# A change to a kernel

A Trainium2 kernel in raw Bass. Each change is traced through the code before it is run; then its result is given, and at the end why.

## The inputs

From the reference program:

~~~python
kernel_name = 'mk_gnn_resnorm_d1_gnn_r32_c59dbb'
_drawn_inputs = setup_inputs
def setup_inputs(seed: int=0):
    np.random.seed(seed)
    _w = jnp.asarray
    def _rec_inputs():
        import jax
        import jax.numpy as jnp
        _gk = jax.random.key(seed)
        x = -0.0003713 + 1 * jax.random.normal(jax.random.fold_in(_gk, 1), (3125, 256), jnp.float32)
        src = jax.random.randint(jax.random.fold_in(_gk, 2), (50000,), 0, 3125, jnp.int32)
        dst = jax.random.randint(jax.random.fold_in(_gk, 3), (50000,), 0, 3125, jnp.int32)
        _o = jnp.argsort(dst, stable=True)
        src = src[_o]
        dst = dst[_o]
        edge_type_8 = jax.random.randint(jax.random.fold_in(_gk, 12), (50000,), 0, 8, jnp.int32)
        return (x, src, dst, edge_type_8)
    x, src, dst, edge_type_8 = _rec_inputs()
    def _L0_gnn_setup():
        import jax, jax.numpy as jnp
        import numpy as np
        N, E = (50000, 25000)
        IN = HID = OUT = 256
        K = 3
        def _gcn_norm(edge_index, num_nodes):
            row, col = (edge_index[0], edge_index[1])
            deg = jax.ops.segment_sum(jnp.ones((edge_index.shape[1],), jnp.float32), col, num_segments=num_nodes)
            dis = jnp.where(deg > 0, jax.lax.rsqrt(jnp.maximum(deg, 1.0)), 0.0)
            return dis[row] * dis[col]
        def _tagconv(x, src, dst, norm, W, b):
            out = x @ W[0]
            h = x
            for k in range(1, K + 1):
                msg = norm[:, None] * h[src]
                h = jax.ops.segment_sum(msg, dst, num_segments=x.shape[0])
                out = out + h @ W[k]
            return out + b
        key = jax.random.key(seed)
        ks = jax.random.split(key, 9)
        s = 0.02
        return {'x': jax.random.normal(ks[0], (N, IN), dtype=jnp.float32), 'edge_index': jax.random.randint(ks[1], (2, E), 0, N, dtype=jnp.int32), 'edge_type': jax.random.randint(ks[2], (E,), 0, 8, dtype=jnp.int32), 'W1': jax.random.normal(ks[3], (K + 1, IN, HID), dtype=jnp.float32) * s, 'b1': jnp.zeros((HID,), dtype=jnp.float32), 'W2': jax.random.normal(ks[4], (K + 1, HID, HID), dtype=jnp.float32) * s, 'b2': jnp.zeros((HID,), dtype=jnp.float32), 'W3': jax.random.normal(ks[5], (K + 1, HID, OUT), dtype=jnp.float32) * s, 'b3': jnp.zeros((OUT,), dtype=jnp.float32)}
    _L0_gnn_all = _L0_gnn_setup()
    _L0_gnn_in = {k: v for k, v in _L0_gnn_all.items() if k in ('W1', 'b1', 'W2', 'b2', 'W3', 'b3')}
    del _L0_gnn_all
    return {'x': x, 'src': src, 'dst': dst, 'edge_type_8': edge_type_8, 'L0_gnn_W1': _L0_gnn_in['W1'], 'L0_gnn_b1': _L0_gnn_in['b1'], 'L0_gnn_W2': _L0_gnn_in['W2'], 'L0_gnn_b2': _L0_gnn_in['b2'], 'L0_gnn_W3': _L0_gnn_in['W3'], 'L0_gnn_b3': _L0_gnn_in['b3']}
def setup_inputs(seed=0):
    import zlib
    import numpy as np
    out = dict(_drawn_inputs(seed))
    spreads = {'L0_gnn_b1': (0.0, 0.544), 'L0_gnn_b2': (0.0, 0.1), 'L0_gnn_b3': (0.0, 0.1)}
    factors = {'L0_gnn_W1': 3.608}
    for name, (base, spread) in spreads.items():
        noise = np.random.default_rng([zlib.crc32(name.encode()), seed]).standard_normal(out[name].shape)
        drawn = base * np.exp(spread * noise) if base else spread * noise
        out[name] = jnp.asarray(drawn.astype(out[name].dtype))
    for name, factor in factors.items():
        out[name] = (out[name] * factor).astype(out[name].dtype)
    return out
~~~

## The kernel

This version passes the check below. Parts that the changes do not touch are left out, as marked.

~~~python
from contextlib import ExitStack
import concourse.bass as bass
from concourse import mybir
P = 128
N = 3125
E = 50000
F = 256
NT = 25
NP = NT * P
TAIL = N - (NT - 1) * P
EVEN = TAIL // 16 * 16
WIN = 128
# ... lines 13 to 16 left out
TD = 19
ND = TD * P
DENSE = [*range(TD), NT - 1]
# ... lines 20 to 28 left out
QW = 5
# ... lines 30 to 32 left out
GV = 5
PG = 2
PW = PG * GV
PF = PW - 1
NPAIR = -(-(N - ND) // (PG * GH))
NE = NPAIR * PW
NR = NE + NTB
NHOP = 2 * (NT - 1 - TD)
NGA = NHOP * PF
NST = GV * (NT - TD)
# ... lines 43 to 52 stand in the diff
HV = HN + 1
KQ = 2
QB = 2 * QW + 1
MID = (GD - 1) / 2
VALID = MID * MID + 0.5
KEYS = NT * GD
BV = 8
NB = -(-NW // BV)
NO = 3
CST = 22
# ... lines 63 to 72 stand in the diff
KEYED = {("V", 0, 3, 5): 0, ("V", 0, 3, 15): 1}
BEHIND_V = {3: (0, 1), 5: (2, 3), 6: (4, 5), 7: (6,), 19: (7,), 21: (8,), 23: (9,), 24: (10,)}
SECOND = 11
MARKS = {("V", 0, 3, 1): 3, ("V", 0, 3, 3): 5, ("V", 0, 3, 5): 7, ("V", 0, 3, 9): 9, ("V", 0, 3, 18): 11, ("V", 0, 3, 22): 13}
SPLITS = {("V", 0, 3, 8): 3, ("V", 0, 3, 11): 4, ("V", 0, 3, 14): 5}
PAIRED = (6, 6, 2, 2)
MID_D, MID_G, LEAD = 8, 14, 16
NW1 = 6
AQ = (0, 1, 2)
VL = 2
# ... lines 83 to 105 left out
def dense(L, k):
    return DENSE[:TD] if (L, k) in LONG else DENSE
def sequence(L, k):
    most, last = [*range(NST - GV)], [*range(NST - GV, NST)]
    if (L, k) == (0, 2):
        return most[:2 * GV] + last + most[2 * GV:]
    return last + most if (L, k) in LONG else most
def schedule():
    out = [("P", 0, 3, t) for t in range(NT)]
    for L in range(3):
        for k in (2, 1, 0):
            done, at, turned, fresh = [], 0, 0, []
            steps = FIRST if (L, k) == (0, 2) else LONGER if (L, k) in LONG else LAST if (L, k) == (2, 0) else STEPS
            for i, t in enumerate(dense(L, k)):
                if L == 0:
                    if i + 1 < len(dense(L, k)):
                        out.append(("S", 0, k, dense(L, k)[i + 1]))
                    elif k > 0:
                        out.append(("S", 0, k - 1, DENSE[0]))
                    out += [("S", 0, k, tile_of(st)) for st in sequence(L, k)[at:steps.get(i, at)] if st % GV == 0]
                out.append(("P", L, k, t))
                if k == 0 and L < 2:
                    out += [("P", L + 1, 3, c) for c in fresh]
                    fresh = done[turned:]
                    out += [("T", L + 1, c) for c in fresh]
                    turned = len(done)
                done.append(t)
                for s in sequence(L, k)[at:steps.get(i, at)]:
                    out.append(("G", L, k, s))
                    if last_step(s):
                        out.append(("P", L, k, tile_of(s)))
                        done.append(tile_of(s))
                at = steps.get(i, at)
        if L < 2:
            out += [("P", L + 1, 3, c) for c in fresh]
            out += [(*what, c) for what in (("T", L + 1), ("P", L + 1, 3)) for c in done[turned:]]
    return out
def by_queue(L, t):
    return L > 0 and t not in (TD - 1, NT - 2)
def tile_of(s):
    return TD + s // GV
def last_step(s):
    return s % GV == GV - 1
def window(g, v):
    return g * GV + (v if g % PG == 0 else (v + 1) % GV)
def fetches(s):
    v, g = s % GV, P // GH * (s // GV)
    q = P // GH if tile_of(s) < NT - 1 else PG
    d = PF * (g // PG) + q * v
    if v < GV - 1:
        return [(d + j, window(g + j, v)) for j in range(q)]
    return [(d + j, window(g + PG * j, v)) for j in range(q // PG)]
def multiplied(s):
    v, g = s % GV, P // GH * (s // GV)
    q = P // GH if tile_of(s) < NT - 1 else PG
    share = PG if last_step(s) else 1
    d = PF * (g // PG) + q * v
    return [(d + j // share, window(g + j, v)) for j in range(q)]
def fetched(L, k):
    hops = [(a, b) for a in range(3) for b in (2, 1, 0)]
# ... lines 166 to 182 stand in the diff
    region = A8[:, :, :].rearrange("p a b -> p (a b)")
    at = [0]
    def take(n, dt=F32):
        v = region[:, at[0]:at[0] + 4 * n].bitcast(dt)
        at[0] += 4 * n
        return v
    gTs = take(2 * NP).rearrange("p (c n) -> p c n", c=2)
    Wf = take(2048).rearrange("p (c k n) -> p c k n", c=2, k=4)
    iot = take(PT * P)
    oh = take(PT * P)
# ... lines 193 to 201 left out
    def op(name, fn, inc=1):
        line.append((name, fn, inc))
    def loop(fns, lp):
        line.append(("loop", fns, lp))
    def opened(e):
        e.sem_inc(S["s_ld"], 1)
        e.sem_inc(S["s_turn"], 1)
    op("sp", opened, 0)
# ... lines 210 to 219 left out
    DG = bank[7]
    op("pe", lambda e: e.matmul(DG[:, 0:NT], oh[:, 0:P], oh[:, 0:NT], start=True, stop=False, skip_group_check=True))
# ... lines 222 to 227 left out
    def deg_pe(e, i, n0):
        e.wait_ge(S["s_lp"], i + n0 + 1)
        e.matmul(DG[:, 0:NT], oh[:, 0:P], oh[:, P:P + NT], start=False, stop=False,
                 skip_group_check=True).then_inc(S["s_ld"], 1)
# ... lines 232 to 245 left out
    def turned(t):
        for c in range(2):
            op("pe", lambda e, c=c: e.transpose(bank[6][:, c * P:(c + 1) * P], gt[:, c * P:(c + 1) * P],
                                                identf[:, :]))
        op("dve", lambda e: e.tensor_copy(gTs[:, :, t * P:(t + 1) * P],
                                          bank[6][:, 0:F].rearrange("p (c m) -> p c m", c=2)))
    def project(L, k, t, acc, first):
        for c in range(2):
            op("pe", lambda e, c=c: e.matmul(acc, gTs[:, c, t * P:(t + 1) * P], Wf[:, c, k, :],
                                             start=(first and c == 0), stop=False, skip_group_check=True))
    def v_out(t, acc, b):
        op("dve", lambda e: e.tensor_scalar(wt, acc, cst[:, 0, t:t + 1], None, ALU.mult))
        op("sp", lambda e: e.dma_start(vd[b][t * P:(t + 1) * P, :], wt), 16)
    op("dve", lambda e: e.memset(xt, 0.0))
    for t in range(NT):
        op("sp", lambda e, t=t: e.dma_start(xt[0:rows(t), :], x[t * P:t * P + rows(t), :]), 16)
        op("dve", lambda e, t=t: e.tensor_scalar(gt, xt, cst[:, 2, t:t + 1], None, ALU.mult))
        turned(t)
    for L in range(3):
# ... lines 265 to 267 left out
        for t in range(NT):
            acc = bank[0][:, 0:F]
            project(L, 3, t, acc, True)
            v_out(t, acc, 1)
        for k in (2, 1, 0):
            for q in range(NQ):
                tiles = list(range(q * PT, min(NT, (q + 1) * PT)))
                accs = {t: bank[(t - q * PT) // 2][:, F * ((t - q * PT) % 2):F * ((t - q * PT) % 2) + F]
                        for t in tiles}
                for t in tiles:
                    project(L, k, t, accs[t], (t - q * PT) % 2 == 0)
# ... lines 279 to 291 left out
                def hop_pe(e, i, n0, ms=s_msg[loops[0] - 1], tiles=tiles, accs=accs):
                    e.wait_ge(S["s_lp"], 2 * i + n0 + n0 - NCH + 2)
                    e.wait_ge(ms, i * 16 + 16)
                    for n, t in enumerate(tiles):
                        mm = e.matmul(accs[t], oh[:, n * P:(n + 1) * P], msg, start=False, stop=False,
                                      skip_group_check=True)
                    mm.then_inc(S["s_ld"], 1)
                loop({"dve": hop_dve, "pool": hop_pool, "pe": hop_pe}, loops[0])
                for t in tiles:
                    acc = accs[t]
                    if k > 0:
                        v_out(t, acc, k % 2)
                        continue
                    if L < 2:
                        op("dve", lambda e, L=L, t=t: e.tensor_scalar(wt, bb[:, L, :], cst[:, 2, t:t + 1], None,
                                                                      ALU.mult))
                        op("dve", lambda e, acc=acc: e.tensor_tensor(wu, acc, wt, ALU.add))
                        op("dve", lambda e: e.tensor_scalar(gt, wu, 0.0, None, ALU.max))
                        turned(t)
                        continue
                    op("sp", lambda e, t=t: e.dma_start(xt[0:rows(t), :], x[t * P:t * P + rows(t), :]), 16)
                    op("dve", lambda e, t=t, acc=acc: e.scalar_tensor_tensor(wt, acc, cst[:, 3, t:t + 1],
# ... lines 314 to 327 left out
    def run(eng, name):
# ... lines 329 to 350 left out
    return run
def low_half(acc, t):
    return (acc[:, F:512], P) if t < NT - 1 else (acc[HALF:P, 0:F], HALF)
# ... lines 354 to 359 left out
def groups_of(i):
    last = [-1] + [(P * (j + 1) - 1) // GW for j in range(TD)] + [NG - 1]
    return list(range(last[i] + 1, last[i + 1] + 1)) if i < len(DENSE) else []
def trailing(sched, empty, split):
# ... lines 364 to 369 left out
    for it in sched:
        if it[0] == "G":
            continue
        if it[0] == "S":
            starts.append(it)
            continue
        if it[0] == "T":
            out.append(it)
            continue
        L, k, t = it[1:]
        if k == 2 and held:
            out.append(held)
            held = None
        if (L, k) == (0, 2):
            if t in dense(L, k):
# ... lines 385 to 391 left out
            waiting.append(it)
# ... lines 393 to 398 left out
        out.append(it)
        if held:
            out.append(held)
        held = ("V",) + it[1:] if k > 0 else None
        if held and (L, k) != (0, 3):
            out.append(held)
            held = None
    return out
def bass_tag_gnn_layernorm(nc, x, xt, table, heads, edges, Ws, bs, vd, vh, out):
    SCHED = schedule()
    pe_no, v_no, t_no, x_no, turn_no = {}, {}, {}, {}, {}
    n_of, free_of = {}, {}
    s_no = {(0, 2, 0): 0}
    steps = 0
    for it in SCHED:
        if it[0] == "T":
# ... lines 415 to 417 left out
        elif it[0] == "S":
            s_no[it[1:]] = len(s_no)
        elif it[0] == "G":
# ... lines 421 to 423 left out
        else:
            pe_no[it[1:]] = len(pe_no)
# ... lines 426 to 428 left out
    p_of = {e: key for key, e in pe_no.items()}
    RING = ring(SCHED)
    HOPS = [(L, k) for L in range(3) for k in (2, 1, 0)]
    for L, k in HOPS:
        for st in range(NST if (L, k) in LONG else NST - GV):
            if last_step(st):
                free_of[(L, k, st)] = ("s_ps", pe_no[(L, k, tile_of(st))] + 1)
    order = {(L, k): sorted(range(NT), key=lambda t: pe_no[(L, k, t)]) for L in range(3) for k in range(4)}
    vbuf = {(L, k): (L + 3 - k) % 2 for L in range(3) for k in (3, 2, 1)}
    with ExitStack() as ctx:
# ... lines 439 to 442 left out
        def sem(name):
            return ctx.enter_context(nc.semaphore(name))
# ... lines 445 to 455 left out
        GB = sb("GB", [P, NSLOT, 512], F16)
        gT = sb("gT", [P, NT, 2, 2, P], F16)
        Whl = sb("Whl", [P, 2, 2, 4, 512], F16)
# ... lines 459 to 462 left out
        ones16 = sb("ones16", [P, P], F16)
# ... lines 464 to 466 left out
        dgw = sb("dgw", [P, QW, GD], F32)
        dgh = sb("dgh", [P, QW, GD], F16)
        thr = sb("thr", [P, 2, QW], F32)
# ... lines 470 to 472 left out
        xr = sb("xr", [P, RB, F], F32)
        t1 = sb("t1", [P, RB, F], F32)
        w = sb("w", [P, RB, F], F32)
        g = sb("g", [P, RB, F], F32)
        lnb = sb("lnb", [P, RB + 2, 12], F32)
        chk = sb("chk", [P, 40], F32)
        want = sb("want", [1, 4], F32)
        flag = sb("flag", [1, 2], I32)
        onesf = sb("onesf", [P, 2], F32)
        v1 = V[1][:, :, :].rearrange("p a b -> p (a b)")
# ... lines 483 to 489 stand in the diff
        OK = g2[:, 0:NO * KEYS * BV].rearrange("p (r u j v) -> p r u j v", r=NO, u=BV // VL, v=VL)
        KBb = g2[:, 3008:3008 + QK * P]
        v0 = V[0][:, :, :].rearrange("p a b -> p (a b)")
        g1 = gT[:, :, :, :, :].rearrange("p a b c d -> p (a b c d)")
        gb = GB[:, :, :].rearrange("p a b -> p (a b)")
        U2 = HV // VL
        OH = v0[0:HP, 6400:6400 + HV * HALF].rearrange("p (u j v) -> p u j v", u=U2, v=VL)
        OQ = v0[0:HP, 8192:8192 + HV * QB].rearrange("p (u j v) -> p u j v", u=U2, v=VL)
        OG = v0[0:HP, 8704:8704 + HV * 4 * NPAIR].rearrange("p (u j v) -> p u j v", u=U2, v=VL)
# ... lines 499 to 506 left out
        G = g1[:, 8960:8960 + 4 * P * (QW + 1)].bitcast(I32).rearrange("p (q s e) -> p q s e", q=QW + 1, s=2)
        wf, tf = (z[:, :, :].rearrange("p a b -> p (a b)") for z in (w, t1))
        gf = v0[:, 10240:10240 + 2 * P * QW].bitcast(F32)
        hI, hm, hp, hq = (tf[0:HP, 32 * i:32 * i + HV].bitcast(I32) for i in range(4))
        hpf, hqf, hs = (tf[0:HP, 128 + 16 * i:128 + 16 * i + HV // 2].bitcast(F16) for i in range(3))
        upto = tf[0:HALF, 192:192 + (QB + 1) // 2].bitcast(F16)[:, 0:QB]
        keys = (tf, g[:, 0:2, :].rearrange("p a b -> p (a b)"))
        bank = [ps(f"pb{i}", [P, 512], F32) for i in range(8)]
        bank_of, free, user = {}, [0, 1, 2, 5, 6], {}
        for e, (L, k, t) in p_of.items():
# ... lines 517 to 526 stand in the diff
            before = [f for f in range(e) if bank_of[f] == b]
            if before:
                user[e] = before[-1]
        last_init = max(e for e in range(NT) if bank_of[e] > 4)
        PB = [bank[bank_of[e]] for e in range(len(p_of))]
        def first_acc(t):
            at = F * (t % 2) if t < len(PAIRED) else 0
            return bank[bank_of[pe_no[(0, 3, t)]]][0:P if t < NT - 1 else HALF, at:at + F]
        def x_part(c, half):
            a, b = XC[c], XC[c + 1]
            return (gT[:, a:b, :, half, :], xT[:, F * a:F * b].rearrange("p (t c n) -> p t c n", c=2, n=P))
        TB = bank[3:5]
        CB = bank[3]
        BB = bank[5:7]
        names = ("s_h s_w s_b s_cst s_cnt s_idx s_wk s_ki s_kt s_kb s_ka s_hs s_oh s_up s_og s_gc s_vis s_ev "
                 "s_ob s_dw s_pl5 s_rl s_wq s_wi s_deg s_dg s_sq s_cs s_whi s_xh s_xd s_pj s_pm s_sm s_c0 s_c5 s_hs64 s_ps s_a1 s_d1 s_a2 "
                 "s_v s_g s_tp s_th s_tl s_z s_ln s_sd s_o s_dd s_st s_ck s_pk s_flag s_turn s_lp "
                 "s_ld s_pl s_at s_at0 s_sg s_dl s_pc s_yg s_yh s_yl s_ps5 s_cp5 s_k5 s_t5 s_s5 s_gm s_nr s_wl").split()
        S = {n: sem(n) for n in names}
        t2 = w[:, 2:4, :]
        s_xl = [sem(f"s_xl{i}") for i in range(RB)]
        s_xt = [sem(f"s_xt{i}") for i in range(2)]
        s_x = [sem(f"s_x{i}") for i in range(len(XC) - 1)]
        s_ol = [sem(f"s_ol{i}") for i in range(RB)]
        s_msg = [sem(f"s_msg{i}") for i in range(9 * NQ)]
        s_gl = [sem(f"s_gl{i}") for i in range(QW + 1)]
        s_vd = [sem(f"s_vd{i}") for i in range(2)]
        s_gb = [sem(f"s_gb{i}") for i in range(NSLOT)]
        split = [w[:, i, :].bitcast(F16).rearrange("p (c h m) -> p c h m", c=2, h=2) for i in range(2)]
        def landings(L, t):
            return 16 * len([key for key, i in x_no.items()
                             if i <= x_no[(L, t)] and n_of[(key[0] - 1, 0, key[1])] % 2 == n_of[(L - 1, 0, t)] % 2])
        block = ctx.enter_context(nc.Block())
        general = general_path(nc, x, edges, Ws, bb, vd, out, A8, bank, cst, dg, w, g, lnb, identf, onesf, S, s_msg)
        def told(eng):
            eng.wait_ge(S["s_flag"], 1)
            return eng.value_load(flag[0:1, 0:1], min_val=0, max_val=1)
        def store(eng, n):
            t = order[(2, 0)][n]
            eng.wait_ge(S["s_o"], n + 1)
            if t == NT - 1:
# ... lines 568 to 663 left out
        def _(pool):
            iota = dict(channel_multiplier=0, allow_small_or_imprecise_dtypes=True)
            pool.memset(ones16[:, :], 1.0).then_inc(S["s_cst"], 1)
# ... lines 667 to 683 left out
            pool.iota(thr[:, 0, :], pattern=[[GD * P, QW]], base=0, channel_multiplier=GD,
# ... lines 685 to 700 left out
            for q in range(QW):
                pool.indirect_dma_start(G[:, q, :, :].rearrange("p s e -> p (s e)"), None, table[:, :],
                                        bass.IndirectOffsetOnAxis(ap=idx[:, q:q + 1], axis=0)).then_inc(s_gl[q], 16)
# ... lines 704 to 712 left out
            for d, a, b in ((0, 1, 1), (1, GRAN, -GRAN), (2, 1, -1), (7, -GRAN * FULL, -1)):
                pool.memset(by[:, d, :, GV - 1], float(a)).then_inc(S["s_pc"], 1)
                pool.memset(by[:, d, :, GV], float(b)).then_inc(S["s_pc"], 1)
            pool.iota(by[:, 6, :, 0:GV - 1], pattern=[[0, NPAIR], [WG, GV - 1]], base=0, **iota).then_inc(S["s_pc"], 1)
            pool.iota(by[:, 6, :, GV + 1:PW], pattern=[[0, NPAIR], [WG, GV - 1]], base=0, **iota).then_inc(S["s_pc"], 1)
            pool.iota(rules[:, 3, 0:NE].rearrange("p (g v) -> p g v", v=GV), pattern=[[GH, NE // GV], [0, GV]],
# ... lines 719 to 725 left out
            picked(to[:, 2, :, 0:GV - 1], 0, NPAIR, GV - 1)
            picked(to[:, 2, :, GV + 1:PW], 1, NPAIR, GV - 1)
            picked(mine[:, 2, NE:NR].unsqueeze(2), 3, NTB, 1)
            picked(to[:, 3, :, GV - 1:GV], 0, NPAIR, 1, -float(GRAN))
            picked(to[:, 3, :, GV:GV + 1], 1, NPAIR, 1, float(GRAN))
# ... lines 731 to 748 left out
            def fetch_edges():
                pool.wait_ge(S["s_cp5"], 2)
                done5(pool.tensor_scalar(mid[:, 0:1], per[:, 4:5], float(FULL), per[:, 5:6], ALU.add, ALU.min))
                done5(pool.tensor_scalar(idx[0:NR, QW:QW + 1], mid[:, 0:1], per[:, 0:1], per[:, 6:7], ALU.mult,
                                         ALU.add))
                pool.indirect_dma_start(G[0:NR, QW, :, :].rearrange("p s e -> p (s e)"), None, table[:, :],
                                        bass.IndirectOffsetOnAxis(ap=idx[0:NR, QW:QW + 1], axis=0))\
                    .then_inc(s_gl[QW], 16)
# ... lines 757 to 762 left out
            def pass_edges():
                pool.wait_ge(S["s_ki"], 1)
                pool.wait_ge(s_gl[QW], 16)
                pool.tensor_copy(wf[0:NR, 0:P], G[0:NR, QW, 0, :]).then_inc(S["s_k5"], 1)
                done5(pool.tensor_copy(wf[0:NR, P:2 * P], G[0:NR, QW, 1, :]))
# ... lines 768 to 794 left out
            for h, (L, k) in enumerate(HOPS):
                pool.wait_ge(s_vd[vbuf[(L, k + 1)]], 16 * (NT + 1) * (h // 2 + 1))
                was = None
                for st in (it[3] for it in SCHED if it[:3] == ("G", L, k)):
                    for d, p in fetches(st):
                        slot, _, before = RING[fetched(L, k) + d]
                        if before not in (None, was):
                            name, count = free_of[before]
                            pool.wait_ge(S[name], count)
                        was = before
                        pool.indirect_dma_start(GB[:, slot, :], None, vh[vbuf[(L, k + 1)]][:, :],
                                                bass.IndirectOffsetOnAxis(ap=KS[:, p:p + 1], axis=0))\
                            .then_inc(s_gb[slot], 16)
            ending(pool, "pool", told(pool))
        @block.scalar
        def _(act):
            act.wait_ge(S["s_cst"], 1)
            act.activation(lnb[:, 0, 0:1], ones16[:, 0:1], ACT.Sign)
            act.wait_ge(S["s_w"], 16)
            act.activation(Whl[:, 0, :, 3, 0:F], W3, ACT.Copy, scale=SW).then_inc(S["s_whi"], 1)
# ... lines 815 to 829 left out
            def scale_start(k, t):
                act.wait_ge(S["s_pj"], s_no[(0, k, t)] + 1)
                acc = PB[pe_no[(0, k, t)]][:, 0:512 if t < NT - 1 else F]
                act.activation(acc, acc, ACT.Copy, scale=cst[:, 7, t:t + 1]).then_inc(S["s_pm"], 1)
            for c in range(3):
                x_high(c)
            for u in range(2):
                w_high(u, Whl[:, 0, u % 2, 2, 0:F], g[:, 2 + u % 2, :])
# ... lines 838 to 848 left out
            act.activation(found[:, :], bank[5][0:4 * NPAIR, 0:1], ACT.Relu, bias=less[:, :]).then_inc(S["s_cp5"], 1)
            act.wait_ge(S["s_dg"], 1)
            act.activation(dg[:, 2, :], dg[:, 1, :], ACT.Sqrt).then_inc(S["s_sq"], 1)
            def kept(c):
                act.wait_ge(S["s_kt"], c + 1)
                act.activation(KBb[:, KQ * P * c:KQ * P * (c + 1)], TB[1][:, 0:KQ * P], ACT.Copy).then_inc(S["s_ka"], 1)
# ... lines 855 to 863 left out
            def last_rows(i):
                act.wait_ge(S["s_ev"], groups_of(i)[-1] + 1)
                if i == TD:
# ... lines 867 to 879 left out
            for it in trailing(SCHED, 0, 2):
                if was == ("V", 0, 3, 3):
                    act.wait_ge(S["s_gc"], 2)
                    act.activation(per[:, :], bank[7][0:NR, 0:8], ACT.Copy).then_inc(S["s_cp5"], 1)
                if KEYED.get(was) == 1:
                    kept(1)
                if was and was[:3] == ("V", 0, 3):
                    for gi in BEHIND_V.get(was[3], ()):
# ... lines 888 to 912 left out
                if it[0] == "T":
# ... lines 914 to 918 left out
                    act.activation(gT[:, t, :, 0, :], TB[j % 2][:, 0:F].rearrange("p (c m) -> p c m", c=2),
# ... lines 920 to 922 left out
                e = pe_no[(L, k, t)]
# ... lines 924 to 931 left out
                if what == "V":
# ... lines 933 to 935 left out
                    act.activation(V[vbuf[(L, k)]][0:r, t, 0:F], PB[e][0:r, 0:F], ACT.Copy,
                                   scale=1.0 / SC).then_inc(S["s_a2"], 1)
                    n = n_of[(L, k, t)]
                    if (L, k) == (0, 2) and 1 <= n <= RB:
                        u = 1 + n
                        w_high(u, Whl[:, 0, u % 2, 2 - u // 2, 0:F], g[:, 2 + u % 2, :])
                    if k == 1 and L < 2 and n < 8:
                        act.wait_ge(S["s_vis"], NG)
                        act.wait_ge(S["s_s5"], 2 + -(-NE // SGW))
                        w_high(NW1 + n + 8 * L, Whl[:, (L + 1) % 2, n // 4, n % 4, 0:F], w[:, 2 + n % 2, :])
# ... lines 946 to 951 left out
                lo, r = low_half(PB[e], t)
# ... lines 953 to 961 left out
                elif L < 2:
# ... lines 963 to 985 left out
        def _(pe):
            def emptied(was):
                if was[1] > 0:
                    pe.wait_ge(S["s_v"], v_no[was] + 1)
                else:
                    pe.wait_ge(S["s_d1"], pe_no[was] - NT + 1)
            def build(gi):
                if gi == 1:
                    emptied((0, 3, 1))
                if gi == len(groups_of(0)):
                    emptied(p_of[last_init])
                if gi >= 2:
                    pe.wait_ge(S["s_ev"], gi - 1)
                for k in range(min(GS, NW - gi * GS)):
# ... lines 1000 to 1003 left out
                    mm = pe.matmul(BB[gi % 2][:, k * KEYS:(k + 1) * KEYS], OB[:, b % NO, vis % BV // VL, :, vis % VL],
                                   OK[:, b % NO, vis % BV // VL, :, vis % VL], start=(k == 0), stop=True, skip_group_check=True)
                mm.then_inc(S["s_vis"], 1)
            pe.wait_ge(S["s_cst"], 1)
            for i in range(HN):
                pe.wait_ge(S["s_oh"], 2 + (i >= 2 * (U2 // 2)))
                mm = pe.matmul(bank[0][0:HALF, 0:QB], OH[:, i // VL, :, i % VL], OQ[:, i // VL, :, i % VL],
                               start=(i == 0), stop=(i == HN - 1), skip_group_check=True)
# ... lines 1012 to 1014 left out
            for n, (m, a) in enumerate(((m_low, 1), (m_from, 0), (m_past, 2))):
                mm = pe.matmul(bank[7][:, 0:QW], m, upto[:, a:a + 2 * QW - 1:2], start=(n == 0), stop=(n == 2),
                               skip_group_check=True)
            mm.then_inc(S["s_cnt"], 1)
            pe.wait_ge(S["s_og"], 1)
            for i in range(HN):
                mm = pe.matmul(bank[5][0:4 * NPAIR, 0:1], OG[:, i // VL, :, i % VL], ones16[0:HP, 0:1], start=(i == 0),
                               stop=(i == HN - 1), skip_group_check=True)
            mm.then_inc(S["s_gc"], 1)
            def first_projection(t):
                e = pe_no[(0, 3, t)]
                if e in user and t >= len(PAIRED):
                    emptied(p_of[user[e]])
                if bank_of[e] > 4 and t >= len(PAIRED):
                    pe.wait_ge(S["s_ev"], len(groups_of(0)))
                pe.wait_ge(S["s_xd"], next(c for c in range(len(XC)) if t < XC[c]))
                acc = first_acc(t)
                r = P if t < NT - 1 else HALF
                for c in range(2):
                    for half, part in ((0, slice(0, F)), (0, slice(F, 512)), (1, slice(0, F))):
                        mm = pe.matmul(acc, gT[:, t, c, half, 0:r], Whl[:, 0, c, 3, part],
                                       start=(c == 0 and half == 0 and part.start == 0),
                                       stop=(c == 1 and half == 1), skip_group_check=True)
                mm.then_inc(S["s_ps"], 1)
# ... lines 1039 to 1047 stand in the diff
                for i in range(GD):
                    at = P * b - i + GD - 1
                    mm = pe.matmul(bank[7][:, b:b + GD * (QW - 1) + 1:GD], places[:, at:at + P], dgh[:, :, i],
                                   start=(b == 0 and i == 0), stop=(i == GD - 1), skip_group_check=True)
            mm.then_inc(S["s_deg"], 1)
            def selected():
                pe.wait_ge(S["s_rl"], 16)
                pe.wait_ge(S["s_dg"], 2)
                pe.matmul(bank[7][0:NR, 0:8], ruled, identf[0:8, 0:8], start=True, stop=False, skip_group_check=True)
                pe.wait_ge(S["s_pc"], RULED)
                pe.wait_ge(S["s_cp5"], 1)
                for j in range(4):
                    mm = pe.matmul(bank[7][0:NR, 4 + j:5 + j], mine[:, j, :], found[:, :], start=False, stop=(j == 3),
                                   skip_group_check=True)
                mm.then_inc(S["s_gc"], 1)
            def swapped(c):
# ... lines 1064 to 1067 left out
                for m in range(2):
                    for q in range(KQ):
                        at = KQ * P * m + P * q
                        mm = pe.transpose(TB[m][:, q * P:(q + 1) * P], keys[c][:, at:at + P], identf[:, :])
# ... lines 1072 to 1077 left out
            def turned():
                pe.wait_ge(S["s_k5"], 2)
                pe.wait_ge(S["s_ka"], QK // KQ)
                for m in range(2):
                    mm = pe.transpose(TB[1][:, m * P:m * P + NR], wf[0:NR, m * P:(m + 1) * P],
                                      identf[0:NR, 0:NR])
                mm.then_inc(S["s_t5"], 1)
            def tail(L, k, acc):
                t, at = NT - 1, (NT - 1) * P
                hi, lo = acc[0:HALF, 0:F], acc[HALF:P, 0:F]
                for c in range(2):
                    pe.matmul(hi, gT[:, t, c, 0, 0:HALF], Whl[:, L % 2, c, k, 0:F], start=(c == 0),
                              stop=(k == 3 and c == 1), skip_group_check=True)
                    pe.matmul(lo, gT[:, t, c, 0, 0:HALF], Whl[:, L % 2, c, k, F:512], start=(c == 0), stop=False,
                              skip_group_check=True)
                for c in range(2):
                    mm = pe.matmul(lo, gT[:, t, c, 1, 0:HALF], Whl[:, L % 2, c, k, 0:F], start=False,
                                   stop=(k == 3 and c == 1), skip_group_check=True)
                return mm
            def project(L, k, t, acc):
                for c in range(2):
                    pe.matmul(acc[:, :], gT[:, t, c, 0, :], Whl[:, L % 2, c, k, :], start=(c == 0), stop=False,
                              skip_group_check=True)
                    mm = pe.matmul(acc[:, F:512], gT[:, t, c, 1, :], Whl[:, L % 2, c, k, 0:F], start=False,
                                   stop=(k == 3 and c == 1), skip_group_check=True)
                return mm
            def started(k, t):
                e = pe_no[(0, k, t)]
                acc = PB[e]
                if e in user:
                    emptied(p_of[user[e]])
# ... lines 1109 to 1111 left out
                    if k < 2:
                        pe.wait_ge(S["s_ev"], NG)
                r, high, low = (P, acc[:, :], slice(0, 512)) if t < NT - 1 else (HALF, acc[0:HALF, 0:F], slice(0, F))
                for c in range(2):
                    pe.matmul(high, gT[:, t, c, 0, 0:r], Whl[:, 0, c, k, low], start=(c == 0), stop=False,
                              skip_group_check=True)
                    if t == NT - 1:
                        pe.matmul(acc[HALF:P, 0:F], gT[:, t, c, 0, 0:r], Whl[:, 0, c, k, F:512], start=(c == 0),
                                  stop=False, skip_group_check=True)
                for c in range(2):
# ... lines 1122 to 1139 stand in the diff
                    slot, use, _ = RING[fetched(L, k) + d]
                    pe.wait_ge(s_gb[slot], 16 * use)
                    if t == NT - 1:
                        for m in range(2):
                            at = HALF * m + GH * j
                            mm = pe.matmul(acc[at:at + GH, 0:F], SG[:, p, :], GB[:, slot, F * m:F * (m + 1)],
                                           start=False, stop=last_step(st), skip_group_check=True)
                        continue
                    mm = pe.matmul(acc[GH * j:GH * j + GH, :], SG[:, p, :], GB[:, slot, :], start=False,
                                   stop=last_step(st), skip_group_check=True)
                mm.then_inc(S["s_ps" if last_step(st) else "s_gm"], 1)
            def work(it, within={}):
                if it[0] == "G":
                    gather(*it[1:])
                    return
# ... lines 1155 to 1157 left out
                if it[0] == "T":
# ... lines 1159 to 1165 left out
                    elif j == 1:
# ... lines 1167 to 1169 left out
                    for c in range(2):
                        at = 2 + j % 2
                        mm = pe.transpose(TB[j % 2][:, c * P:(c + 1) * P], g[:, at, c * P:(c + 1) * P],
# ... lines 1173 to 1176 left out
                e = pe_no[(L, k, t)]
                if k < 3 and t not in dense(L, k):
                    reckon(L, k, t)
                    return
                if (L, k) == (0, 3):
# ... lines 1182 to 1184 left out
                    if t == NT - 2:
                        turned()
                    return
                if L == 0:
                    pe.wait_ge(S["s_pm"], s_no[(L, k, t)] + 1)
                elif e in user:
                    emptied(p_of[user[e]])
# ... lines 1192 to 1197 left out
                elif k == 3:
                    pe.wait_ge(S["s_tl"], t_no[(L, t)] + 1)
                acc = PB[e]
                if L > 0:
                    mm = tail(L, k, acc) if t == NT - 1 else project(L, k, t, acc)
                if k < 3 and t == NT - 1:
# ... lines 1204 to 1206 left out
                    for a in range(NT - 1):
                        for other in within.get(a, ()):
                            work(other)
                        pe.matmul(acc[0:HALF, 0:F], AT[:, a, TC:TC + HALF], src[:, a, 0:F], start=False, stop=False,
                                  skip_group_check=True)
                        pe.matmul(acc[HALF:P, 0:F], AT[:, a, TC:TC + HALF], src[:, a, F:512], start=False,
                                  stop=(a == NT - 2), skip_group_check=True)
                    mm = pe.matmul(acc[0:HALF, 0:F], AT[:, NT - 1, TC:TC + HALF], src[:, NT - 1, 0:F], start=False,
                                   stop=True, skip_group_check=True)
                elif k < 3:
# ... lines 1217 to 1220 left out
                    for n, a in enumerate(order[(L, k + 1)] if t == 0 else range(NT)):
                        for other in within.get(n, ()):
                            work(other)
# ... lines 1224 to 1226 left out
                        elif n % 3 == 0 and n // 3 < len(coming):
# ... lines 1228 to 1230 left out
                        if a < NT - 1:
                            mm = pe.matmul(acc[:, :], A8[:, a, t * P:(t + 1) * P], src[:, a, :], start=False,
                                           stop=(n == NT - 1), skip_group_check=True)
# ... lines 1234 to 1236 left out
                        mm = pe.matmul(acc[:, 0:F], A8[:, a, t * P:(t + 1) * P], src[:, a, 0:F], start=False,
                                       stop=(n == NT - 1), skip_group_check=True)
# ... lines 1239 to 1251 left out
            for it in SCHED:
                k, t = (3, it[2]) if it[0] == "T" else it[2:]
                if it[0] == "P" and k < 3:
                    hop_over = k == 0 and t == order[(it[1], 0)][-1]
                if k == 3 and it[1] == 0 and t >= AHEAD:
                    within.setdefault(t - AHEAD, []).append(it)
                elif k == 3 and it[1] > 0 and hop_over:
                    within.setdefault(LATER[sum(map(len, within.values()))], []).append(it)
                elif it[0] == "S":
                    place = MID_G if starts else LEAD if it[1:] == (0, 2, DENSE[1]) else MID_D
                    starts.append(it)
                    within.setdefault(place, []).append(it)
                elif it[0] == "P" and (starts or (k, t) == (2, 0)):
                    work(it, within)
                    within, starts = {}, []
                elif it[:3] != ("P", 0, 3) or t >= 6:
                    work(it)
                if it[:3] == ("P", 0, 3):
                    for gi in BEHIND_P.get(t, ()):
# ... lines 1271 to 1275 left out
        def _(dve):
# ... lines 1277 to 1305 left out
            dve.tensor_copy(upto, bank[0][0:HALF, 0:QB]).then_inc(S["s_up"], 1)
            dve.wait_ge(S["s_cnt"], 2)
            dve.tensor_scalar(idx[:, 0:QW], bank[7][:, 0:QW], -1.0, 0.0, ALU.add, ALU.max).then_inc(S["s_idx"], 1)
# ... lines 1309 to 1313 left out
            dve.scalar_tensor_tensor(Whl[:, 0, :, 3, F:512], W3, SW, Whl[:, 0, :, 3, 0:F], ALU.mult,
# ... lines 1315 to 1325 left out
            def distance(q):
                dve.wait_ge(s_gl[q], 16)
                dve.tensor_tensor(gf[:, q * P:(q + 1) * P], G[:, q, 1, :], thr[:, 1, q:q + 1].broadcast_to([P, P]),
# ... lines 1329 to 1336 left out
            def keyed(c, half):
# ... lines 1338 to 1340 left out
                s_ = G[:, KQ * c:KQ * (c + 1), 0, :]
# ... lines 1342 to 1351 left out
            def kept(c):
                n = KQ * P
                dve.wait_ge(S["s_kt"], c + 1)
                dve.tensor_scalar(KKb[:, n * c:n * (c + 1)], TB[0][:, 0:n], MID - VALID, None,
# ... lines 1356 to 1358 left out
            for u in range(2):
                w_low(u, Whl[:, 0, u % 2, 2, F:512], g[:, 2 + u % 2, :])
# ... lines 1361 to 1363 left out
            for q in range(len(AQ), QW):
# ... lines 1365 to 1381 left out
            dve.tensor_scalar(dg[:, 1, :], bank[7][:, 0:NT], 1.0, None, ALU.max).then_inc(S["s_dg"], 1)
            dve.tensor_copy(dg[:, 0, :], bank[7][:, 0:NT]).then_inc(S["s_dg"], 1)
# ... lines 1384 to 1429 left out
            def verdict(part):
                if part == 0:
                    verdict_maxima()
                elif part == 1:
# ... lines 1434 to 1439 left out
            def verdict_maxima():
# ... lines 1441 to 1453 left out
                dl_(dve.tensor_reduce(chk[:, 33:34], dg[:, 0, 0:TD], AX.X, ALU.add))
# ... lines 1455 to 1464 left out
            def turned():
                dve.wait_ge(S["s_t5"], 1)
                dve.tensor_copy(KS[:, :], TB[1][:, 0:NR]).then_inc(S["s_s5"], 1)
                dve.tensor_copy(KD[:, :], TB[1][:, P:P + NR]).then_inc(S["s_s5"], 1)
# ... lines 1469 to 1484 left out
            for it in trailing([it for it in SCHED if it[0] != "S"], 4, 6):
# ... lines 1486 to 1497 left out
                if was == ("V", 0, 3, NT - 3):
                    turned()
# ... lines 1500 to 1509 left out
                if it[0] == "T":
# ... lines 1511 to 1515 left out
                    dve.scalar_tensor_tensor(gT[:, t, :, 1, :], gT[:, t, :, 0, :], -SC,
                                             TB[j % 2][:, 0:F].rearrange("p (c m) -> p c m", c=2),
# ... lines 1518 to 1521 left out
                e = pe_no[(L, k, t)]
# ... lines 1523 to 1532 left out
                r = low_half(PB[e], t)[1]
                hi = PB[e][0:r, 0:F]
# ... lines 1535 to 1540 left out
                if what == "V":
# ... lines 1542 to 1555 left out
                    if k == 1 and L < 2 and n < 8:
                        w_low(NW1 + n + 8 * L, Whl[:, (L + 1) % 2, n // 4, n % 4, F:512], w[:, 2 + n % 2, :])
                    if (L, k) == (0, 2) and 1 <= n <= RB:
                        u = 1 + n
                        w_low(u, Whl[:, 0, u % 2, 2 - u // 2, F:512], g[:, 2 + u % 2, :])
                    if k == 2 and L and n == 2:
                        for l in (0, 1) if L == 1 else (2,):
                            largest(12 * NT + l, Whl[:, l % 2].rearrange("p c k n -> p (c k) n")[:, :, 0:F], AX.XY)
# ... lines 1564 to 1576 left out
                elif L < 2:
# ... lines 1578 to 1598 left out
                else:
# ... lines 1600 to 1612 left out
                    if n == NT - 1:
# ... lines 1614 to 1616 left out
                        dl_(dve.scalar_tensor_tensor(lt, PB[e][HALF:P, 0:F], cst[HALF:P, 4, t:t + 1],
# ... lines 1618 to 1639 left out
                                                     ALU.add))
                    else:
                        dl_(dve.tensor_tensor(lg[:, :, 10:11], lg[:, :, 10:11], lg[:, :, 7:8], ALU.mult))
                        dl_(dve.tensor_tensor(lg[:, :, 11:12], lg[:, :, 10:11], lg[:, :, 8:9], ALU.add))
                    dl_(dve.reciprocal(lg[:, :, 9:10], lg[:, :, 11:12]))
                    dve.scalar_tensor_tensor(lg[:, :, 10:11], lg[:, :, 6:7], -1.0, lg[:, :, 9:10], ALU.mult,
                                             ALU.mult).then_inc(S["s_nr"], 1)
            ending(dve, "dve", bad)
def kernel(**inputs):
    import numpy as _np
# ... lines 1650 to 1656 stand in the diff
    srcp = _np.concatenate([src, _np.zeros(WIN, _np.int32)])
    dstp = _np.concatenate([dst, pad])
    at = _np.arange(0, E, GRAN)[:, None] + _np.arange(WIN)[None, :]
    past = _np.repeat(_np.array([[0] * WIN + [-1] * WIN], _np.int32), GV * WG, axis=0)
    xp = _np.concatenate([_np.asarray(inputs["x"]), _np.zeros((NP - N, F), _np.float32)])
    arrays = {"x": _np.ascontiguousarray(inputs["x"]),
              "xt": _np.ascontiguousarray(xp.reshape(NT, P, 2, P).transpose(3, 0, 2, 1).reshape(P, NT * F)),
              "table": _np.ascontiguousarray(_np.concatenate([_np.concatenate([srcp[at], dstp[at]], axis=1), past])),
              "edges": _np.ascontiguousarray(_np.stack([_np.concatenate([src, _np.zeros(NCH * P - E, _np.int32)]),
                                                        dstp[:NCH * P]]).reshape(2, P, NCH)),
# ... lines 1667 to 1679 left out
~~~

## The check

Each version is built for the chip and then run in the instruction-level simulator with its race detector on. The run must end, and the outputs must be finite and agree with the reference within bounds. A version can fail by a data race, a semaphore race, a deadlock, NaN or inf, wrong values, a read of memory that it has not written, or a refusal by the build. The simulator fills memory that was never written with NaN and refuses most reads of bytes that still belong to an earlier tile.

## Change 1, to the kernel above

~~~diff
--- before.py
+++ after.py
@@ -43,10 +43,11 @@
 LONG = ((0, 2), (0, 0), (1, 0))
 WG = WIN // GRAN
 FULL = (GV - 1) * WG
-NSLOT, NFIRST = 24, 16
+NSLOT, NFIRST, NLENT = 30, 16, 8
+SCRATCH = 4096
 SGW = 18
-FIRST = {3: 2, 5: 5, 6: 7, 8: 10, 9: 15, 11: 17, 12: 20, 14: 22, 15: 25, 16: 27, 18: 30}
-STEPS = {4: 5, 8: 10, 11: 15, 15: 20, 19: 25}
+FIRST = {4: 5, 7: 10, 8: 15, 11: 20, 14: 25, 18: 30}
+STEPS = {7: 8, 12: 15, 19: 25}
 JZ = 1536
 HP = 125
 HN = N // HP
@@ -63,10 +64,9 @@
 SPREAD = 17
 RULED = 24
 OUTSIDE = 4096.0
-LONGER = {2: 5, 5: 10, 8: 15, 12: 20, 15: 25, 18: 30}
-LAST = {4: 5, 8: 10, 11: 15, 15: 20, 18: 25}
+LONGER = {5: 10, 10: 18, 15: 25, 18: 30}
+LAST = {7: 8, 12: 15, 18: 25}
 LAG = 3
-KEEP = 18
 LATER = (0, 2, 5, 9, 10, 15)
 AHEAD = 9
 BEHIND_P = {6: (4, 5), 7: (6,)}
@@ -166,17 +166,27 @@
     before = hops[:hops.index((L, k))]
     return NGA * len(before) + PF * sum(hop in LONG for hop in before)
 def ring(sched):
-    slots, use, before = list(range(NFIRST)), {}, {}
+    slots, use, before = [*range(NFIRST), *range(NFIRST + NLENT, NSLOT)], {}, {}
     out = {}
     for L, k, s in (it[1:] for it in sched if it[0] == "G"):
-        if (L, k) == (0, 1) and len(slots) == NFIRST:
-            slots = list(range(NFIRST, NSLOT)) + slots
+        if (L, k) == (0, 1) and len(slots) < NSLOT:
+            slots = list(range(NFIRST, NFIRST + NLENT)) + slots
         for d, _ in fetches(s):
             b = slots.pop(0)
             slots.append(b)
             use[b] = use.get(b, 0) + 1
             out[fetched(L, k) + d] = (b, use[b], before.get(b))
             before[b] = (L, k, s)
+    return out
+def openers(sched):
+    out, run = {}, None
+    for it in sched:
+        if it[0] == "G":
+            run = run or it[1:]
+            if it[3] % GV == 0:
+                out.setdefault(run, []).append(tile_of(it[3]))
+        elif not (it[0] == "P" and it[2] < 3 and it[3] not in dense(*it[1:3])):
+            run = None
     return out
 def general_path(nc, x, edges, Ws, bb, vd, out, A8, bank, cst, dg, w, g, lnb, identf, onesf, S, s_msg):
     line = []
@@ -483,7 +493,7 @@
         xT = v1.bitcast(F32)
         W3 = g[:, 0:2, :]
         w1 = Whl[:, 1, :, :, :].rearrange("p c k n -> p (c k n)")
-        g2 = GB[:, NFIRST:NSLOT, :].rearrange("p a b -> p (a b)")
+        g2 = GB[:, NFIRST:NFIRST + NLENT, :].rearrange("p a b -> p (a b)")
         OB = w1[:, 0:NO * P * BV].rearrange("p (r u j v) -> p r u j v", r=NO, u=BV // VL, v=VL)
         iotaB = w1[:, 3072:3072 + P * VL].rearrange("p (j v) -> p j v", v=VL)
         KKb = w1[:, 3328:3328 + QK * P]
@@ -517,10 +527,12 @@
             few = (L, k) == (0, 2) or (L, k) == (0, 3) and not 10 <= t < 17
             if (L, k) == (0, 3) and t < len(PAIRED):
                 b = PAIRED[t]
-            elif (L, k, t) == (0, 2, 0) or k < 3 and t not in dense(L, k):
+            elif k < 3 and t not in dense(L, k):
+                b = 6 if (L, k) != (0, 2) and t < NT - 1 and (t - TD) % 2 == 0 else 7
+            elif (L, k, t) == (0, 2, 0):
                 b = 7
             else:
-                b = next(i for i in free if not few or i < 5)
+                b = next(i for i in free if (not few or i < 5) and (i < 6 or (L, k) == (0, 3)))
                 free.remove(b)
                 free.append(b)
             bank_of[e] = b
@@ -1039,9 +1051,6 @@
             pe.wait_ge(S["s_wl"], 1)
             for t in range(6):
                 first_projection(t)
-            for n in range(KEEP):
-                pe.matmul(TB[1][:, :], ones16[:, :], Whl[:, 0, n % 2, 3, :], start=True, stop=True,
-                          skip_group_check=True)
             pe.wait_ge(S["s_pl5"], 2)
             pe.wait_ge(S["s_dw"], 3)
             for b in range(GD):
@@ -1122,18 +1131,22 @@
                     mm = pe.matmul(acc[0:r, 0:F], gT[:, t, c, 1, 0:r], Whl[:, 0, c, k, 0:F], start=False, stop=False,
                                    skip_group_check=True)
                 mm.then_inc(S["s_pj"], 1)
+            OPENED = openers(SCHED)
+            def opened(L, k, t):
+                e = pe_no[(L, k, t)]
+                if L == 0:
+                    pe.wait_ge(S["s_pm"], s_no[(L, k, t)] + 1)
+                    return
+                emptied(p_of[user[e]])
+                if t == NT - 1:
+                    tail(L, k, PB[e])
+                else:
+                    project(L, k, t, PB[e])
             def gather(L, k, st):
                 t = tile_of(st)
-                e = pe_no[(L, k, t)]
-                acc = bank[7]
-                if st % GV == 0 and L == 0:
-                    pe.wait_ge(S["s_pm"], s_no[(L, k, t)] + 1)
-                elif st % GV == 0:
-                    emptied(p_of[user[e]])
-                    if t == NT - 1:
-                        tail(L, k, acc)
-                    else:
-                        project(L, k, t, acc)
+                acc = PB[pe_no[(L, k, t)]]
+                for other in OPENED.get((L, k, st), ()):
+                    opened(L, k, other)
                 for j, (d, p) in enumerate(multiplied(st)):
                     if (L, k) == (0, 2):
                         pe.wait_ge(S["s_s5"], 3 + p // SGW)
@@ -1650,7 +1663,7 @@
     import concourse.bacc as _bacc
     from concourse import mybir as _mybir
     from concourse.bass_utils import run_bass_kernel_spmd as _run
-    nc = _bacc.Bacc("TRN2", target_bir_lowering=False, num_devices=1)
+    nc = _bacc.Bacc("TRN2", target_bir_lowering=False, num_devices=1, dynamic_dma_scratch_size=SCRATCH)
     src = _np.asarray(inputs["src"])
     dst = _np.asarray(inputs["dst"])
     pad = _np.full(WIN, -1, _np.int32)
~~~

### Trace

1. Hunks in order.
- `NSLOT` 24→30, `NLENT=8`, `SCRATCH=4096`, new `FIRST`, `STEPS`: size of `GB`, number of `s_gb`, placement of G steps.
- New `LONGER`, `LAST`; `KEEP` dropped.
- `ring`: starts with slots 0-15 and 24-29, with 16-23 added at hop (0,1). New `openers`.
- `g2` is now `GB[:, 16:24]`.
- `bank_of`: gathered tiles take bank 6 or 7; the rotation loses bank 6 outside (0,3).
- The `KEEP` matmuls into `TB[1]` (bank 4) are removed.
- `gather` uses `PB[...]` and opens all tiles of a run first (`s_pm`, `s_v`, `s_d1`).
- `Bacc` gets `dynamic_dma_scratch_size=4096`.

2. Space. `GB` grows by 6×512×2 = 6144 bytes per partition, and the scratch falls from 16384 to 4096, freeing 12288. The net gain is 6144 bytes. Six more semaphores are taken; `NQ` is left out, so that total cannot be formed. The Trainium skill, "Debugging Trainium Hangs", warns that too many descriptors for the carveout hang the Pool queue. Each fetch is one 128-row indirect DMA, and up to 30 can now be outstanding. How many fit in 4096 bytes, the Trainium skill does not say; this stays open.

3. `g2` covers 8 slots, 4096 F16, the same bytes as before. `ring` lends them only at (0,1), and `len(slots)` = 22 < 30 fires once. Slots 24-29 are written by a fetch before any read, through `pe.wait_ge(s_gb[slot], 16 * use)`.

4. Fetch counts. `GH` is left out; `NGA = NHOP*PF` = 10×9 = 90 over 5 tiles gives 18 per tile. With q=4 that is 4,4,4,4,2, so GH=32.

5. Runs from `openers`. A P item of a gathered tile does not reset the run; a dense P or an S item does.
- `STEPS`: i=7 gives steps 0-7 (opens 19, 20); i=12 gives 8-14 (opens 21); i=19 gives 15-24 (opens 22, 23).
- Banks: 19→6, 20→7, 21→6, 22→7, 23→6, 24 (gathered)→7.
- `LONGER`, order 25-29 then 0-24: i=5 opens 24 (7), 19 (6); i=10 gives steps 5-12, opening 20 (7), 21 (6); i=15 gives 13-19, opening 22 (7); i=18 gives 20-24, opening 23 (6).
No run opens two tiles on one bank, and each step with st%5==0 falls in exactly one run, so every tile is opened once.

6. Can `emptied(p_of[user[e]])` wait for a tile not yet finished on PE? With `STEPS`, run 2 is keyed at step 8 and opens 21 on bank 6, whose user is 19, finished at step 4. Run 3 opens 22 on bank 7 (user 20, finished at step 9) and 23 on bank 6 (user 21, finished at step 14). With `LONGER`, run 2 has users 24 and 19, both done in run 1; run 3 opens 22 with user 20, finished at step 9; run 4 opens 23 with user 21, finished at step 14. `pe_no` follows finishing order, which keeps these users the previous ones. All waits point backwards.

7. Layer 0, `started`. S items of a run are placed in `starts` and run inside dense tile i, so both starts precede any gather of the run.
- (0,2): all gathered tiles use bank 7. `sequence` is 0-9, 25-29, 10-24, and `FIRST` cuts at 5,10,15,20,25,30: exactly one whole tile per run. Each start's user finished earlier.
- (0,1) `STEPS`: at i=7 S19 (6) and S20 (7); at i=12 S21, user 19 done; at i=19 S22, user 20, and S23, user 21, both done by i=12.
- (0,0) `LONGER`: i=5 S24 (7, user (0,1,22)), S19 (6, user (0,1,23)); i=10 S20, S21; i=15 S22, user 20 done in run 2; i=18 S23, user 21 done at i=15.
The `s_pm` waits are the same counts, taken earlier, for starts already issued.

8. Is bank 6 still in use as `BB[1]`? Its first gathered use is S(0,1,19). `started` holds `pe.wait_ge(S["s_ev"], NG)` under `k < 2`; the guarding condition above it, lines 1109-1111, is left out. Dense hop tiles with k<2 took bank 6 under that guard before, so PE has met the wait by then. For (0,3) the allocation expression gives the same banks, so `last_init` is unchanged. The user of S(0,1,19) becomes the last (0,3) tile on bank 6, emptied long before through `s_v`.

9. The ring with split tiles. `free_of` for a last step is `s_ps` at `pe_no+1`; for other steps the lines (421-423) are left out, and `gather` increments `s_gm` there. A slot is reused 22 or 30 fetches later, and a step fetches at most 4, so `before` is always an earlier step, and the pool waits on a step whose own fetches were issued earlier. The skip `before not in (None, was)` compares each fetch. At (0,1) the lent slots have `before=None`; their order after the last `g2` use rests on the `s_vd` wait at the hop head, with the same slots and hop as before. In (0,2), 5×18+9 = 99 fetches rotate over 22 slots without touching 16-23.

10. Do early openings at L>0 read `gT` or `Whl` too soon? `project(L,k,t)` for k<3 reads `gT[:, t]`, for which PE waited on `s_xt` or `s_tl` at P(L,3,t), a previous hop. `Whl[:, L%2]` is rewritten for L+2 during hop (L+1,1), after all of layer L. An opening moves only within its run.

11. Accumulation bits. Tile 20 is opened with `start` on bank 7, receives steps 5-7, then dense tiles run on banks 0,1,2,5, then steps 8-9. The Trainium skill, "PSUM — Partial Sum Buffer", limits the clearing to the bank of the output, and nothing else writes banks 6 or 7 in between. Bank 5 is used for dense tiles as before.

12. Trailing consumers. Can a dense tile wait for an evacuation that lies behind an unfinished tile? Consumers follow P order. The rotation is four banks (three in (0,2), as before). In layer 0, S(i+1) runs inside tile i and needs tile i-3 emptied. Evacuation may be delayed by `waiting`, whose lines (385-398) are left out. Since `s_d1` counts by `pe_no`, the printed lines show no cycle; one less bank in rotation is the unclosed part.

13. Hop (0,2) timing. The first gathers move from i=3 to i=4 and the tail tile to i=8 (formerly i=8-9). The end at i=18 is unchanged.

14. The removed `KEEP` block holds no waits or increments. The next uses of bank 4 are transposes that overwrite `TB[1]` before it is read, gated by `s_kt` and `s_t5`.

15. Weighing. No fault follows from the printed lines. The riskiest new access is the early write into bank 6 or 7 for a second tile, closed by `emptied(p_of[user[e]])` in `opened` and `started`. Open points are the smaller descriptor scratch against 30 slots and the four-bank rotation against left-out trailing lines; either would show as a hang or refusal. The forecast is a pass.

Verdict before the run: it passes the check (chance of passing: 77 in 100).

### Result

The version deadlocked.

~~~text
DeadlockException: Deadlock detected!
simulate(): machine quiescent with 42 timeline(s) still parked — deadlock:
  core 0 I-10437: parked on SemWait { wait: SyncWait { sync_type: semaphore, id: 139, ant_name: Some("s_d1"), wait_mode: sem_ge_imm, wait_value: Some(65), wait_reg: None }, receive_overhead_ns: 29 }
  core 0 I-10454: p
~~~

## Trying a fix

The printed wait is `s_d1` at 65; the next line is cut. In `emptied`, 65 means `pe_no` 89, which counting `schedule()` gives to (0,0,7). With `LONGER` 5:10, tiles 24 and 19 both finish behind tile 5, so (1,3,5), (1,3,24), (1,3,19) take 90-92 and tile 8 takes 93. The change left four rotating banks, so 93 reuses 89's bank. But `started(0, 8)` runs inside tile 7: PE waits for the emptying of the tile it is still accumulating. Tiles 21 and 22 behind 15 repeat this for `started(0, 18)` inside 17. A repair can shorten the rotation between those dense tiles. Giving later layers' k=3 projections of tiles 19-24 banks 6 and 7 does so for both places, keeping the new runs.

~~~diff
--- before.py
+++ after.py
@@ -528,5 +528,5 @@
             if (L, k) == (0, 3) and t < len(PAIRED):
                 b = PAIRED[t]
-            elif k < 3 and t not in dense(L, k):
+            elif L > 0 and k == 3 and t >= TD or k < 3 and t not in dense(L, k):
                 b = 6 if (L, k) != (0, 2) and t < NT - 1 and (t - TD) % 2 == 0 else 7
             elif (L, k, t) == (0, 2, 0):
~~~

Tile 8 now follows tile 6 on its bank, and tile 18 follows 16. Each moved projection follows its own gathered tile, whose evacuation its transpose already needs. Bank 6 is next opened at i=10 and 18, bank 7 at 10 and 15, after the projections at 7, 12 and 17. The last projection, of 23, precedes the next hop's gathers. Left-out `trailing` lines and faults later than this stop remain the risk; a pass is likelier. Chance of passing: 77 in 100.

The patched version passed the check.

The pass confirms that no start now waits for its own tile, in either printed place; the bank line was the only edit, and the patched version was not run on a chip. It cures the fault and keeps the longer runs. It gives up some freedom of banks 6 and 7: a later gathered opening, such as that of tile 20, now also waits for a projection's evacuation. Handing out fewer projections behind one dense tile in `schedule` would be another place.

## Why change 1 failed

The rule comes from the code: `started` runs inside the previous dense tile, so the previous user of its bank must be neither that tile nor an item that PE issues after it. The earlier kernel was protected by five rotating banks and, in `LONGER`, one gathered tile per run, hence at most two projections between two dense tiles. A chip would hang too (not run): the Trainium skill, "Debugging Trainium Hangs", lists unsatisfiable semaphore waits as a cause of hangs.

The trace in hindsight. Step 12 went wrong: "S(i+1) runs inside tile i and needs tile i-3 emptied." It assumed that only dense tiles rotate. That holds in (0,1); in (0,2) three banks give i-2; in (0,0) the printed line `out += [("P", L + 1, 3, c) for c in fresh]` puts next-layer tiles into the same rotation. Step 5 had listed two gathered tiles in one `LONGER` run but did not follow them through `done` and `fresh`. Step 12 left the rotation open against the omitted `trailing` lines, though `schedule` and `bank_of` decide it, so "no cycle" there and "No fault follows" in step 15 are false. Step 7 checked only the starts of gathered tiles. Step 11 says that nothing else writes banks 6 or 7 between steps 7 and 8; in (0,1) the start of tile 21 writes bank 6 inside dense tile 12, before step 8. That is harmless, since tile 20 is on bank 7.

Step 13 is also off: old `FIRST` gathered the tail tile at i=9 only. The scratch doubt of step 2 was not the fault: the patched version keeps `SCRATCH = 4096`, which settles nothing about the chip.

To carry over. When a change shrinks a rotating set of PSUM banks or regroups the schedule, list every item that draws from the rotation in order, interleaved next-layer items included. For each start issued inside another tile's loop, compute the previous user of its bank and check that it is neither the tile still being computed nor an item issued after it.
